# A change to a kernel

A Trainium2 kernel in raw Bass. Each change is traced through the code before it is run; then its result is given, and at the end why.

## The inputs

The reference program's inputs, by name, type and shape:

~~~text
x: float32 [8, 256, 256]
ctx_768: float32 [8, 120, 192]
L0_xattn_W_proj: float32 [192, 256]
L0_xattn_b_proj: float32 [256]
L0_xattn_g_state: float32 [256]
L0_xattn_beta_state: float32 [256]
L0_xattn_g_input: float32 [256]
L0_xattn_beta_input: float32 [256]
L0_xattn_g_out: float32 [256]
L0_xattn_beta_out: float32 [256]
L0_xattn_W_u: float32 [512, 256]
L0_xattn_b_u: float32 [256]
L0_xattn_W_r: float32 [512, 256]
L0_xattn_b_r: float32 [256]
L0_xattn_W_n: float32 [512, 256]
L0_xattn_b_n: float32 [256]
L1_xattn_ln1_g: float32 [256]
L1_xattn_ln1_b: float32 [256]
L1_xattn_a1_Wq: float32 [256, 1024]
L1_xattn_a1_Wk: float32 [256, 1024]
L1_xattn_a1_Wv: float32 [256, 1024]
L1_xattn_a1_Wo: float32 [1024, 256]
L1_xattn_a1_bo: float32 [256]
L1_xattn_ln2_g: float32 [256]
L1_xattn_ln2_b: float32 [256]
L1_xattn_a2_Wq: float32 [256, 1024]
L1_xattn_a2_Wk: float32 [192, 1024]
L1_xattn_a2_Wv: float32 [192, 1024]
L1_xattn_a2_Wo: float32 [1024, 256]
L1_xattn_a2_bo: float32 [256]
L1_xattn_ln3_g: float32 [256]
L1_xattn_ln3_b: float32 [256]
L1_xattn_ff_Wp: float32 [256, 2048]
L1_xattn_ff_bp: float32 [2048]
L1_xattn_ff_Wo: float32 [1024, 256]
L1_xattn_ff_bo: float32 [256]
~~~

## The kernel

This version passes the check below. Parts that the changes do not touch are left out, as marked.

~~~python
from collections import namedtuple
from contextlib import ExitStack
import concourse.bass as bass
from concourse import mybir
F32 = mybir.dt.float32
F32R = mybir.dt.float32r
ALU = mybir.AluOpType
ACT = mybir.ActivationFunctionType
AX = mybir.AxisListType
B, S, D = 8, 256, 256
SC, DC = 120, 192
HEADS, DH = 16, 64
PAIRS = HEADS // 2
FF = 1024
KT = D // 128
NT = S // 128
EPS = 1e-5
L0B = 2
# ... lines 19 to 24 stand in the diff
         "L1_xattn_ln1_g", "L1_xattn_ln1_b", "L1_xattn_ln2_g", "L1_xattn_ln2_b",
         "L1_xattn_ln3_g", "L1_xattn_ln3_b"]
NPC = KT * len(PCOLS) + 2 * FF // 128
ROWS = ["L0_xattn_b_proj", "L0_xattn_g_out", "L0_xattn_beta_out", "L1_xattn_a1_bo", "L1_xattn_a2_bo", "L1_xattn_ff_bo"]
WSETS = [["L0_xattn_W_proj", "L0_xattn_W_r", "L0_xattn_W_u", "L0_xattn_W_n"],
# ... lines 30 to 32 left out
KTILES = {"L0_xattn_W_proj": 2, "L0_xattn_W_r": 4, "L0_xattn_W_u": 4, "L0_xattn_W_n": 4,
# ... lines 34 to 36 left out
NCOL = {w: D if w.startswith("L0") or w.endswith("Wo") else 2 * FF if w.endswith("Wp") else HEADS * DH for w in KTILES}
WIDTH = {w: KTILES[w] * NCOL[w] for w in KTILES}
WCHUNKS = [-(-sum(WIDTH[w] for w in ws) // CH) for ws in WSETS]
HALF = CH // 2
AT = {"L0_xattn_W_proj": 0, "L0_xattn_W_r": 512, "L0_xattn_W_u": 1536, "L0_xattn_W_n": 2560,
# ... lines 42 to 57 stand in the diff
       columns(A2W + "q", 1), columns(A2W + "v", 1), whole(2, 6, 2048), whole(2, 7, 3072)] \
    + [whole(3, c, 4096 + c * CH) for c in range(4)] + [whole(3, 4, 0), whole(3, 5, 1024)]
Phase = namedtuple("Phase", "n cols gamma beta bias wo")
A1 = Phase(1, S, "L1_xattn_ln1_g", "L1_xattn_ln1_b", "L1_xattn_a1_bo", "L1_xattn_a1_Wo")
A2 = Phase(2, SC, "L1_xattn_ln2_g", "L1_xattn_ln2_b", "L1_xattn_a2_bo", "L1_xattn_a2_Wo")
FFN = Phase(3, 0, "L1_xattn_ln3_g", "L1_xattn_ln3_b", "L1_xattn_ff_bo", "L1_xattn_ff_Wo")
STEPS = 2 * B * PAIRS
# ... lines 65 to 80 left out
def build(nc, x, ctx_p, weights, params, rows, ident_in, x1_dram, x2_dram, x3_dram, out):
    es = ExitStack()
    with es:
        def sb(name, shape, dt=F32, where=es):
            return where.enter_context(nc.sbuf_tensor(name, shape, dt))
        def sem(name):
# ... lines 87 to 93 stand in the diff
        neg_half = sb("neg_half", [128, L0T])
        ve = sb("var_eps", [128, L0T])
        ve2 = sb("var_eps2", [128, L0T])
        negm = sb("neg_mean", [128, L0T])
# ... lines 98 to 116 left out
        with ExitStack() as l0:
            rb0 = sb("l0_rows_bc", [128, 3, D], where=l0)
            negmx = sb("l0_neg_mean_x", [128, L0T], where=l0)
            nmrx = sb("l0_neg_mean_rstd_x", [128, L0T], where=l0)
            x0 = sb("l0_x", [128, 2, L0T, D], where=l0)
            c0 = sb("l0_ctx", [SC, 2, L0B, D], where=l0)
            xTf = sb("l0_xT", [128, 2, KT, L0T * 128], where=l0)
# ... lines 124 to 130 stand in the diff
            tkh = sb("l0_tok_hi", [SC, L0B, D], F32R, where=l0)
            tkl = sb("l0_tok_lo", [SC, L0B, D], F32R, where=l0)
            nm0 = sb("l0_negmax", [128, L0T], where=l0)
            nms0 = sb("l0_negmax_scaled", [128, L0T], where=l0)
            sum0 = sb("l0_sum", [128, L0T], where=l0)
            e2 = sb("l0_eps_sum2", [128, L0T], where=l0)
            p0 = sb("l0_p", [128, L0T, SC], where=l0)
            pTh0 = sb("l0_pT_hi", [SC, L0T * 128], F32R, where=l0)
            pTl0 = sb("l0_pT_lo", [SC, L0T * 128], F32R, where=l0)
            rt = sb("l0_rhat", [128, L0T, D], where=l0)
            xh0 = sb("l0_xhat", [128, L0T, D], where=l0)
            psf = sb("l0_psT", [128, KT, L0T * 128], where=l0)
            psh = sb("l0_psT_hi", [128, KT, L0T * 128], F32R, where=l0)
            psl = sb("l0_psT_lo", [128, KT, L0T * 128], F32R, where=l0)
            inf = sb("l0_inT", [128, KT, L0T * 128], where=l0)
            inh = sb("l0_inT_hi", [128, KT, L0T * 128], F32R, where=l0)
            inl = sb("l0_inT_lo", [128, KT, L0T * 128], F32R, where=l0)
            tr = sb("l0_tanh_r", [128, KT, L0T * 128], where=l0)
            rph = sb("l0_rps_hi", [128, KT, L0T * 128], F32R, where=l0)
            rpl = sb("l0_rps_lo", [128, KT, L0T * 128], F32R, where=l0)
            tu = sb("l0_tanh_u", [128, KT, L0T * 128], where=l0)
            keep = sb("l0_keep", [128, KT, L0T * 128], where=l0)
            cand = sb("l0_cand", [128, KT, L0T * 128], where=l0)
            x1o = sb("l0_out", [128, L0T, D], where=l0)
        with ExitStack() as l1:
            xin = sb("x_in", [128, NT, D], where=l1)
            xhat = sb("xhat", [128, NT, D], where=l1)
            hf = xhat
            xb = sb("x_plus_bias", [128, 2, NT, D], where=l1)
            hh = sb("hT_hi", [128, 2, KT, S], F32R, where=l1)
            hl = sb("hT_lo", [128, 2, KT, S], F32R, where=l1)
            xo = sb("x_out", [128, NT, D], where=l1)
            with ExitStack() as att:
                qkh = sb("qkT_hi", [128, PAIRS, 2, S], F32R, where=att)
                qkl = sb("qkT_lo", [128, PAIRS, 2, S], F32R, where=att)
                vv = sb("v_hi_lo", [128, NT, HEADS * VW], F32R, where=att)
                p = sb("p", [128, 2, 2, NT * S], where=att)
                pTh = sb("pT_hi", [128, 2, 2, NT * S], F32R, where=att)
                pTl = sb("pT_lo", [128, 2, 2, NT * S], F32R, where=att)
                negmax = sb("negmax", [128, 2, NT, 2], where=att)
                expsum = sb("expsum", [128, 2, NT, 2], where=att)
                rs = sb("rsum", [128, 2, NT * 2], where=att)
                rT = sb("rsumT", [128, 2, S], where=att)
                ob = sb("oT_low_values", [128, S], where=att)
                of = sb("oT", [128, 2, S], where=att)
                on = sb("oT_scaled", [128, S], where=att)
                oh = sb("oT_hi", [128, PAIRS, S], F32R, where=att)
# ... lines 178 to 184 stand in the diff
            fu = p[:, 0, 1, :].rearrange("p (a n) -> p a n", a=2)
            fh = qkh[:, :, 0, :]
            fl = qkl[:, :, 0, :]
        bank = [es.enter_context(nc.psum_tensor(f"bank{i}", [128, 512], F32)) for i in range(8)]
# ... lines 189 to 193 left out
        staged = [sem(f"weights_staged{i}") for i in range(STAGES)]
        w_hi_ready = sem("w_hi_ready")
        w_ready = sem("w_ready")
        z = {n: sem("l0_" + n) for n in (
            "x_in0", "x_in1", "c_in0", "c_in1", "rows_in", "xT", "cT", "xT_full", "xT_hi", "xT_split", "cT_hi", "cT_split", "stats",
            "rstd", "xhat", "tokT", "tok", "tokT_hi", "tokT_split", "tok_full", "tok_hi", "tok_split", "scores",
            "negmax", "exp", "pT", "pT_hi", "pT_split", "routed", "rstats", "rrstd", "rhat", "psT", "ps_full",
            "ps_hi", "ps_split", "inT", "in_full", "in_hi", "in_split", "gate_r", "tanh_r", "rps", "rps_hi",
            "rps_split", "gate_u", "tanh_u", "kept", "gate_n", "cand", "new_step", "new", "new_tok", "ostats", "orstd",
            "ohat", "scaled", "out", "stored")}
# ... lines 204 to 210 stand in the diff
        def wcols(name, kt, lo_col, n):
            a = AT[name] + kt * NCOL[name] + lo_col
            return WH[:, a:a + n], WL[:, a:a + n]
        def load_weights(sp, first, last):
# ... lines 215 to 237 stand in the diff
            else:
                nc.vector.tensor_tensor(dst, src, hi, ALU.subtract).then_inc(w_ready, 1)
        def v_bank(b, c):
            return bank[7 if b < B or c == 0 else 3]
        def v_rows(b):
            return 128 if b < B else SC
        def v_src(b, c):
            return v_bank(b, c)[0:v_rows(b), :].rearrange("p (g e d) -> p g e d", g=4, e=2)
        def v_dst(b, c, low):
            part = vv[0:v_rows(b), c // 2, c % 2 * 4 * 2 * VW:(c % 2 + 1) * 4 * 2 * VW]
            part = part.rearrange("p (g s d) -> p g s d", g=4, s=4)
            return part[:, :, 1:3, :] if low else part[:, :, 0:4:3, :]
        def first_c():
            return bank[4][:, :].rearrange("p (k n) -> p k n", k=KT)[:, :, 0:L0B * SC]
        def first_tokT():
            return bank[4][:, :].rearrange("p (k n) -> p k n", k=KT)[:, :, 0:L0B * SC]
        def c_src():
            return bank[7][:, :].rearrange("p (k n) -> p k n", k=KT)[:, :, 0:SC]
        def k_bank(b, c):
            return bank[3 if c == 1 or b == B else 7]
        def k_src(b, c, e):
            return k_bank(b, c)[e * DH:(e + 1) * DH, 0:4 * SC].rearrange("p (g n) -> p g n", g=4)
# ... lines 260 to 267 left out
        def score_bank(G, e):
            return bank[(2 * G + e) % 3 if G < STEPS // 2 else G % 3]
        def scores_at(G, e, t):
            if G < STEPS // 2:
                return score_bank(G, e)[:, t * S:(t + 1) * S]
            return score_bank(G, e)[:, t * S + e * SC:t * S + (e + 1) * SC]
        def cols_of(G):
            return S if G < STEPS // 2 else SC
# ... lines 276 to 279 left out
        def _(sp):
            for a in (z, y):
                sp.sem_inc(a["stored"], 16)
            def batches(dram, first, n):
                return dram[bass.ds(first, n), :, :].rearrange("b (t p) d -> p (b t) d", p=128)
            def load_x(it):
                if it >= 2:
                    sp.wait_ge(z["xT"], it - 1)
                    sp.wait_ge(z["xhat"], it - 1)
                sp.dma_start(x0[:, it % 2, :, :], batches(x, it * L0B, L0B)).then_inc(z[f"x_in{it % 2}"], 16)
            def load_c(it):
# ... lines 291 to 297 stand in the diff
            load_c(0)
            sp.dma_start(ident[:, :], ident_in).then_inc(consts_in, 16)
            load_x(0)
            sp.dma_start(pp[:, :], params).then_inc(consts_in, 16)
            load_weights(sp, 0, 1)
            for i in range(len(ROWS)):
                sp.dma_start(row(ROWS[i]), rows[i:i + 1, :].partition_broadcast(128)).then_inc(z["rows_in"], 16)
            load_weights(sp, 1, STAGES)
            load_x(1)
            load_c(1)
            load_weights(sp, STAGES, 12 - STAGES)
# ... lines 309 to 312 left out
            load_weights(sp, 12 - STAGES, 12)
            for it in range(NI):
                store_first(it)
            sp.wait_ge(z["stored"], 16 * (NI + 1))
            source = (x1_dram, x2_dram, x3_dram)
            result = (x2_dram, x3_dram, out)
            def load(b):
                if b >= 1:
                    sp.wait_ge(y["xb"], b)
                    sp.wait_ge(y["xhat"], b * NT)
                if b >= B:
                    sp.wait_ge(y["stored"], 16 * (b - B + 2))
                sp.dma_start(xin[:, :, :], batches(source[b // B], b % B, 1)).then_inc(y["in"], 16)
# ... lines 326 to 343 stand in the diff
                    sp.dma_start(rT[e * DH:(e + 1) * DH, G % 2, :], sums_dram[G % 2, e:e + 1, :].partition_broadcast(DH)
                                 ).then_inc(y["rT"], 16)
            load(0)
            load_context(B)
# ... lines 348 to 354 stand in the diff
                    load(b + 2)
                if i == 5 and B < b + 2 < 2 * B:
                    load_context(b + 2)
                if b == 1 and i < 4:
                    load_weights(sp, 12 + i, 13 + i)
                if b == B - 1 and i >= 2 and i < 6:
                    load_weights(sp, 14 + i, 15 + i)
                if b == B + 1 and i < 4:
# ... lines 363 to 368 stand in the diff
                    load(b + 2)
                store(b)
            sp.wait_ge(y["stored"], 16 * (3 * B + 1))
        @block.gpsimd
        def _(pool):
            nc.gpsimd.memset(neg_half[:, :], -0.5).then_inc(neg_half_ready, 1)
            pool.wait_ge(neg_half_ready, 1)
            def scale_and_shift(inv, var, shift, nm, stats, done, it):
                pool.wait_ge(stats, it + 1)
                nc.gpsimd.tensor_tensor(inv[:, :], var[:, :], neg_half[:, :], ALU.pow).then_inc(done, 1)
                pool.wait_ge(done, 2 * it + 1)
                nc.gpsimd.tensor_tensor(shift[:, :], nm[:, :], inv[:, :], ALU.mult).then_inc(done, 1)
# ... lines 381 to 388 left out
            def gain_out(it):
# ... lines 390 to 392 left out
                nc.gpsimd.tensor_tensor(x1o[:, :, :], x1o[:, :, :],
                                        row("L0_xattn_g_out").unsqueeze(1).broadcast_to([128, L0T, D]),
                                        ALU.mult).then_inc(z["scaled"], 1)
                pool.wait_ge(z["scaled"], it + 1)
                nc.gpsimd.tensor_tensor(x1o[:, :, :], x1o[:, :, :],
                                        row("L0_xattn_beta_out").unsqueeze(1).broadcast_to([128, L0T, D]),
# ... lines 399 to 434 left out
            def split_o(G):
                pool.wait_ge(y["o_sum"], G + 1)
                pool.wait_ge(y["rT"], 32 * (G + 1))
                if G >= 1:
                    pool.wait_ge(y["o_lo"], G)
                nc.gpsimd.tensor_tensor(on[:, :].rearrange("p (t q) -> p t q", t=NT),
                                        of[:, G % 2, :].rearrange("p (t q) -> p t q", t=NT),
                                        rT[:, G % 2, :].rearrange("p (q t) -> p t q", t=NT),
                                        ALU.mult).then_inc(y["o_norm"], 1)
                pool.wait_ge(y["o_norm"], G + 1)
                nc.gpsimd.tensor_tensor(oh[:, G % PAIRS, :], on[:, :], ones[:, :], ALU.mult).then_inc(y["o_hi"], 1)
                pool.wait_ge(y["o_hi"], G + 1)
                nc.gpsimd.tensor_tensor(ol[:, G % PAIRS, :], on[:, :], oh[:, G % PAIRS, :].bitcast(F32),
                                        ALU.subtract).then_inc(y["o_lo"], 1)
# ... lines 449 to 467 left out
        def _(act):
# ... lines 469 to 478 left out
            def hi_context(it):
                act.wait_ge(z["cT"], it + 1)
                nc.scalar.copy(cTh[:, :, :], first_c()).then_inc(z["cT_hi"], 1)
# ... lines 482 to 496 left out
            def hi_pT(it):
                act.wait_ge(z["pT"], it + 1)
                nc.scalar.copy(pTh0[:, :], bank[2][0:SC, :]).then_inc(z["pT_hi"], 1)
# ... lines 500 to 596 left out
            def round_context(b):
                act.wait_ge(y["cT"], b - B + 1)
                nc.scalar.copy(ch[:, :, :], c_src()).then_inc(y["cT_hi"], 1)
# ... lines 600 to 609 left out
            def round_pT(G):
                r, n = (128, NT * S) if cols_of(G) == S else (SC, S)
                for e in range(2):
                    act.wait_ge(y["pT"], 2 * G + e + 1)
                    nc.scalar.copy(pTh[0:r, G % 2, e, 0:n], bank[4 + e][0:r, 0:n]).then_inc(y["pT_hi"], 1)
            def copy_low_values(G):
                act.wait_ge(y["o"], G + 1)
                if G >= 1:
                    act.wait_ge(y["o_sum"], G)
                nc.scalar.copy(ob[0:DH, :], bank[6][DH:128, 0:S])
                nc.scalar.copy(ob[DH:128, :], bank[6][0:DH, S:2 * S]).then_inc(y["o_low"], 1)
# ... lines 621 to 668 left out
            def step_cross(G):
# ... lines 670 to 690 left out
                if b == B and i in (3, 4):
                    act.wait_ge(y["wo"], B)
# ... lines 693 to 696 left out
            def feed_forward(b):
                it = b - 2 * B
                for j in range(FF // 128):
                    act.wait_ge(y["up"], it * 8 + j + 1)
                    if 8 * it + j >= 2:
                        act.wait_ge(y["glu"], it * 8 + j - 1)
                    nc.scalar.activation(gl[:, j % 2, :], bank[j % 4][:, S:2 * S], ACT.Gelu,
                                         bias=pp[:, NPC - 8 + j:NPC - 7 + j]).then_inc(y["gelu"], 1)
# ... lines 705 to 712 left out
            def round_f(it, j):
                act.wait_ge(y["glu"], it * 8 + j + 1)
# ... lines 715 to 727 left out
            for G in range(STEPS // 2):
                step_self(G)
            for G in range(STEPS // 2, STEPS):
# ... lines 731 to 734 left out
        def _(dve):
            dve.wait_ge(consts_in, 16 * 2)
            def statistics(src, dst, n, sm, base):
                for t in range(n):
                    nc.vector.bn_stats(st6[:, t, :], src(t)).then_inc(sm, 1)
                dve.wait_ge(sm, base + n)
                apart(dve)
                for t in range(n):
                    nc.vector.bn_aggr(dst[:, t, :], st6[:, t, :]).then_inc(sm, 1)
                dve.wait_ge(sm, base + 2 * n)
                for t in range(n):
                    nc.vector.tensor_scalar(dst[:, t, 1:2], dst[:, t, 1:2], EPS, None, ALU.add).then_inc(sm, 1)
            def normalise(dst, src, stat, inv, n, done):
                for t in range(n):
                    nc.vector.tensor_scalar(dst(t), src(t), stat[:, t, 0:1], inv[:, t:t + 1],
                                            ALU.subtract, ALU.mult).then_inc(done, 1)
            steps = 0
            def moments(src, dst):
                nonlocal steps
                for t in range(L0T):
                    last = nc.vector.bn_stats(st6[:, t, :], src(t))
# ... lines 756 to 758 left out
                for t in range(L0T):
                    last = nc.vector.bn_aggr(dst[:, t, :], st6[:, t, :])
# ... lines 761 to 770 left out
            def lo_xT(it):
                for kt in range(KT):
                    dve.wait_ge(z["xT_hi"], KT * it + kt + 1)
                    last = nc.vector.tensor_tensor(xTl[:, kt, :], bank[(5, 0)[kt]][:, :], xTh[:, kt, :].bitcast(F32),
                                                   ALU.subtract)
# ... lines 776 to 783 stand in the diff
                    last = nc.vector.scalar_tensor_tensor(out=tTl[:, m, :], in0=first_tokT()[:, m, :],
                                                          scalar=pcol("L0_xattn_b_proj", m),
                                                          in1=tTh[:, m, :].bitcast(F32), op0=ALU.add, op1=ALU.subtract)
                last.then_inc(z["tokT_split"], 1)
            def full_tokens(it):
# ... lines 789 to 791 left out
                nc.vector.tensor_tensor(tkf[:, :, :], bank[4][0:SC, :].rearrange("p (b n) -> p b n", b=L0B),
                                        row("L0_xattn_b_proj")[0:SC].unsqueeze(1).broadcast_to([SC, L0B, D]),
                                        ALU.add).then_inc(z["tok_full"], 1)
            def lo_tokens(it):
                dve.wait_ge(z["tok_hi"], it + 1)
                nc.vector.tensor_tensor(tkl[:, :, :], tkf[:, :, :], tkh[:, :, :].bitcast(F32),
                                        ALU.subtract).then_inc(z["tok_split"], 1)
            def max_first(it):
# ... lines 800 to 803 left out
                nc.vector.tensor_scalar(nms0[:, :], nm0[:, :], D ** -0.5, None, ALU.mult).then_inc(z["negmax"], 1)
            def lo_pT(it):
                dve.wait_ge(z["pT_hi"], it + 1)
                nc.vector.tensor_tensor(pTl0[:, :], bank[2][0:SC, :], pTh0[:, :].bitcast(F32),
                                        ALU.subtract).then_inc(z["pT_split"], 1)
            def lo_state(it):
                for kt in range(KT):
                    dve.wait_ge(z["ps_hi"], KT * it + kt + 1)
                    last = nc.vector.tensor_tensor(psl[:, kt, :], psf[:, kt, :], psh[:, kt, :].bitcast(F32),
                                                   ALU.subtract)
                last.then_inc(z["ps_split"], 1)
            def lo_routed(it):
                for kt in range(KT):
                    dve.wait_ge(z["in_hi"], KT * it + kt + 1)
                    last = nc.vector.tensor_tensor(inl[:, kt, :], inf[:, kt, :], inh[:, kt, :].bitcast(F32),
                                                   ALU.subtract)
                last.then_inc(z["in_split"], 1)
            def routed_stats(it):
# ... lines 822 to 828 left out
                moments(lambda t: bank[(1, 3)[t // 2]][:, t % 2 * D:(t % 2 + 1) * D], mv2)
                nc.vector.tensor_scalar(negm2[:, :], mv2[:, :, 0], -1.0, None, ALU.mult)
                nc.vector.tensor_tensor(ve2[:, :], mv2[:, :, 1], e2[:, :], ALU.add).then_inc(z["rstats"], 1)
            def out_stats(it):
# ... lines 833 to 835 left out
                moments(lambda t: bank[(1, 3)[t // 2]][:, t % 2 * D:(t % 2 + 1) * D], mv)
                nc.vector.tensor_scalar(negm[:, :], mv[:, :, 0], -1.0, None, ALU.mult)
                nc.vector.tensor_scalar(ve[:, :], mv[:, :, 1], 4.0 * EPS, None, ALU.add).then_inc(z["ostats"], 1)
            def first_layer(it):
# ... lines 840 to 855 left out
                for m in range(KT):
                    dve.wait_ge(z["rps_hi"], it * KT + m + 1)
                    nc.vector.scalar_tensor_tensor(out=rpl[:, m, :], in0=tr[:, m, :], scalar=0.5,
                                                   in1=rph[:, m, :].bitcast(F32), op0=ALU.mult,
                                                   op1=ALU.subtract).then_inc(z["rps_split"], 1)
# ... lines 861 to 879 left out
                for m in range(KT):
# ... lines 881 to 885 left out
                    nc.vector.tensor_tensor(cand[:, m, :], cand[:, m, :], keep[:, m, :], ALU.subtract
# ... lines 887 to 917 left out
            def prepare_lo(b):
                dve.wait_ge(y["h_hi"], b + 1)
                nc.vector.tensor_tensor(hl[:, b % 2, :, :], hf[:, :, :], hh[:, b % 2, :, :].bitcast(F32),
# ... lines 921 to 928 stand in the diff
                    for e in range(2):
                        nc.vector.tensor_reduce(negmax[:, G % 2, :, e],
                                                score_bank(G, e)[:, :].rearrange("p (t n) -> p t n", t=NT),
# ... lines 932 to 935 left out
                        score_bank(G, 0)[:, :].rearrange("p (t n) -> p t n", t=NT)[:, :, 0:2 * SC]
                        .rearrange("p t (e n) -> p t e n", e=2), AX.X, ALU.max, negate=True
                    ).then_inc(y["negmax"], 2)
# ... lines 939 to 945 stand in the diff
                r, n = (128, NT * S) if cols_of(G) == S else (SC, S)
                for e in range(2):
                    dve.wait_ge(y["pT_hi"], 2 * G + e + 1)
                    nc.vector.tensor_tensor(pTl[0:r, G % 2, e, 0:n], bank[4 + e][0:r, 0:n],
                                            pTh[0:r, G % 2, e, 0:n].bitcast(F32),
                                            ALU.subtract).then_inc(y["pT_lo"], 1)
            def add_low_values(G):
                dve.wait_ge(y["o_low"], G + 1)
                if G >= 2:
                    dve.wait_ge(y["o_norm"], G - 1)
                nc.vector.tensor_tensor(of[0:DH, G % 2, :], bank[6][0:DH, 0:S], ob[0:DH, :], ALU.add)
                nc.vector.tensor_tensor(of[DH:128, G % 2, :], bank[6][DH:128, S:2 * S], ob[DH:128, :], ALU.add
                                        ).then_inc(y["o_sum"], 1)
            def residual(b):
                dve.wait_ge(y["xb"], b + 1)
                dve.wait_ge(y["stored"], 16 * (b + 1))
                if b < 2 * B:
                    dve.wait_ge(y["wo"], b + 1)
                else:
                    dve.wait_ge(y["down"], 8 * (b - 2 * B + 1))
                for t in range(NT):
                    acc = bank[7][:, t * D:(t + 1) * D] if b < 2 * B else bank[7 - t][:, 0:D]
                    last = nc.vector.tensor_tensor(xo[:, t, :], acc, xb[:, b % 2, t, :], ALU.add)
                last.then_inc(y["out"], 1)
            def self_low(b, g):
                dve.wait_ge(y["qk_hi"], products_until(b, g))
                nc.vector.tensor_tensor(qkl[:, g, :, :], qk_src(), qkh[:, g, :, :].bitcast(F32),
                                        ALU.subtract).then_inc(y["qk_lo"], 1)
            def keys_low(b, c):
                dve.wait_ge(y["qk_hi"], key_product(b, c))
                for e in range(2):
                    last = nc.vector.tensor_tensor(k_dst(kdl, c, e), k_src(b, c, e), k_dst(kdh, c, e).bitcast(F32),
                                                   ALU.subtract)
                last.then_inc(y["qk_lo"], 1)
            def queries_low(b, c):
                dve.wait_ge(y["qk_hi"], query_product(b, c))
                nc.vector.tensor_tensor(qkl[:, 2 * c:2 * c + 2, 0, :], q_src(b, c),
                                        qkh[:, 2 * c:2 * c + 2, 0, :].bitcast(F32),
                                        ALU.subtract).then_inc(y["qk_lo"], 1)
            def values_low(b, c):
                dve.wait_ge(y["v_hi"], value_product(b, c))
                nc.vector.tensor_tensor(v_dst(b, c, True), v_src(b, c), v_dst(b, c, False).bitcast(F32),
                                        ALU.subtract).then_inc(y["v_lo"], 1)
# ... lines 989 to 1077 left out
            def f_low(it, j):
                dve.wait_ge(y["f_hi"], it * 8 + j + 1)
                nc.vector.tensor_tensor(fl[:, j, :], fu[:, j % 2, :], fh[:, j, :].bitcast(F32),
                                        ALU.subtract).then_inc(y["f_lo"], 1)
            def feed_forward(b):
                it = b - 2 * B
                for j in range(FF // 128):
                    dve.wait_ge(y["gelu"], it * 8 + j + 1)
                    if 8 * it + j >= 2:
                        dve.wait_ge(y["f_lo"], it * 8 + j - 1)
                    nc.vector.scalar_tensor_tensor(out=fu[:, j % 2, :], in0=bank[j % 4][:, 0:S],
                                                   scalar=pp[:, NPC - 16 + j:NPC - 15 + j], in1=gl[:, j % 2, :],
                                                   op0=ALU.add, op1=ALU.mult).then_inc(y["glu"], 1)
                    if j >= 1:
                        f_low(it, j - 1)
                    if it == 0 and j == 1:
                        add_low_values(STEPS - 1)
# ... lines 1095 to 1121 left out
            for G in range(STEPS // 2):
                step_self(G)
            for G in range(STEPS // 2, STEPS):
# ... lines 1125 to 1128 left out
        def _(pe):
            def product(dst, terms):
                n = len(terms)
                for i, ((lh, ll), (rh, rl)) in enumerate(terms):
                    nc.tensor.matmul(dst, lh, rh, start=(i == 0), stop=False)
                    nc.tensor.matmul(dst, lh, rl, start=False, stop=False)
# ... lines 1135 to 1140 stand in the diff
                    pe.wait_ge(z["ps_full"], KT * it)
                for t in range(L0T):
                    for kt in range(KT):
                        last = nc.tensor.transpose(bank[(5, 0)[kt]][:, t * 128:(t + 1) * 128],
# ... lines 1145 to 1151 stand in the diff
                    for kt in range(KT):
                        last = nc.tensor.transpose(bank[4][:, kt * 256 + c * SC:kt * 256 + (c + 1) * SC],
                                                   c0[:, it % 2, c, kt * 128:(kt + 1) * 128], ident[0:SC, 0:SC])
                last.then_inc(z["cT"], 1)
# ... lines 1156 to 1172 stand in the diff
                pe.wait_ge(z["tokT_split"], it + 1)
                if it >= 1:
                    pe.wait_ge(z["pT_split"], it)
                for t in range(L0T):
                    tt, cc = slice(t * 128, (t + 1) * 128), slice(t // NT * SC, (t // NT + 1) * SC)
                    last = product(bank[2][:, t * 128:t * 128 + SC],
                                   [((xTh[:, kt, tt], xTl[:, kt, tt]), (tTh[:, kt, cc], tTl[:, kt, cc]))
                                    for kt in range(KT)])
                last.then_inc(z["scores"], 1)
            def first_pT(it):
# ... lines 1183 to 1185 left out
                last.then_inc(z["pT"], 1)
            def first_routed(it):
# ... lines 1188 to 1193 left out
                for t in range(L0T):
                    tt = slice(t * 128, (t + 1) * 128)
                    last = product(bank[(1, 3)[t // 2]][:, t % 2 * D:(t % 2 + 1) * D],
                                   [((pTh0[:, tt], pTl0[:, tt]), (tkh[:, t // NT, :], tkl[:, t // NT, :]))])
                last.then_inc(z["routed"], 1)
            def state_T(it):
# ... lines 1200 to 1203 left out
                for t in range(L0T):
                    for kt in range(KT):
                        last = nc.tensor.transpose(bank[(5, 0)[kt]][:, t * 128:(t + 1) * 128],
                                                   xh0[:, t, kt * 128:(kt + 1) * 128], ident[:, :])
# ... lines 1208 to 1215 left out
            def new_T(it):
                pe.wait_ge(z["new"], KT * (it + 1))
                pe.wait_ge(z["in_full"], KT * min(it + 2, NI))
                for t in range(L0T):
                    for kt in range(KT):
                        last = nc.tensor.transpose(
                            bank[(1, 3)[t // 2]][:, t % 2 * D + kt * 128:t % 2 * D + (kt + 1) * 128],
# ... lines 1223 to 1284 left out
            def prepare(b, bk):
                pe.wait_ge(y["xhat"], NT * (b + 1))
                for t in range(NT):
                    for kt in range(KT):
                        last = nc.tensor.transpose(bank[bk][:, kt * S + t * 128:kt * S + (t + 1) * 128],
# ... lines 1290 to 1296 stand in the diff
                last.then_inc(y["cT"], 1)
            def scores(G):
                b, g = divmod(G, PAIRS)
                if 1 <= G < STEPS // 2:
                    pe.wait_ge(y["exp"], 2 * G - 1)
                if G >= STEPS // 2:
                    pe.wait_ge(y["exp"], max(STEPS, 2 * G - 4))
# ... lines 1304 to 1306 left out
                for t in range(NT):
                    tt = slice(t * 128, (t + 1) * 128)
                    if b < B:
                        for n, (lhs, rhs) in enumerate(((qkh, qkh), (qkh, qkl), (qkl, qkh))):
# ... lines 1311 to 1315 left out
                    else:
                        last = product(score_bank(G, 0)[:, t * S:t * S + 2 * SC],
                                       [((qkh[:, g, 0, tt], qkl[:, g, 0, tt]), (kdh[:, g, :], kdl[:, g, :]))])
                last.then_inc(y["scores"], 1)
            def transpose_p(G):
                cols = cols_of(G)
                for e in range(2):
                    pe.wait_ge(y["exp"], 2 * G + e + 1)
                    if G >= 1:
                        pe.wait_ge(y["pT_lo"], 2 * G + e - 1)
# ... lines 1326 to 1331 left out
                    last.then_inc(y["pT"], 1)
            def weighted_values(G):
# ... lines 1334 to 1336 left out
                if G >= 1:
                    pe.wait_ge(y["o_sum"], G)
                pe.wait_ge(y["pT_lo"], 2 * G + 2)
                pe.wait_ge(y["v_lo"], values_until(b, g))
                for e in range(2):
                    dst = bank[6][:, e * S:(e + 1) * S]
                    for j in range(tiles):
                        vs = vv[0:r, j, (2 * g + e) * VW:(2 * g + e + 1) * VW]
                        pc = slice(j * S, (j + 1) * S)
                        nc.tensor.matmul(dst, vs, pTh[0:r, G % 2, e, pc], start=(j == 0), stop=False)
                        last = nc.tensor.matmul(dst, vs, pTl[0:r, G % 2, e, pc], start=False, stop=(j == tiles - 1))
                last.then_inc(y["o"], 1)
            def project_out(b, first, last_g):
# ... lines 1350 to 1356 left out
                for g in range(first, last_g):
                    pe.wait_ge(y["o_lo"], b * PAIRS + g + 1)
                    for t in range(NT):
                        tt = slice(t * 128, (t + 1) * 128)
                        wh, wl = wcols(phase_of(b).wo, g, 0, D)
                        dst = bank[7][:, t * D:(t + 1) * D]
                        nc.tensor.matmul(dst, oh[:, g, tt], wh, start=(g == 0 and t == 0), stop=False)
                        nc.tensor.matmul(dst, oh[:, g, tt], wl, start=False, stop=False)
                        last = nc.tensor.matmul(dst, ol[:, g, tt], wh, start=False,
                                                stop=(g == PAIRS - 1 and t == NT - 1))
                if last_g == PAIRS:
                    last.then_inc(y["wo"], 1)
            def hidden(b):
                return [(hh[:, b % 2, kt, :], hl[:, b % 2, kt, :]) for kt in range(KT)]
            def project_self(b, g):
# ... lines 1372 to 1377 left out
                for i, w in enumerate((A1W + "q", A1W + "k")):
                    last = product(bank[3][:, i * S:(i + 1) * S],
                                   [(wcols(w, kt, g * 128, 128), h[kt]) for kt in range(KT)])
                last.then_inc(y["qk"], 1)
            def project_values(b, c):
                if value_product(b, c) >= 2:
                    pe.wait_ge(y["v_lo"], value_product(b, c) - 1)
                if b < B:
# ... lines 1386 to 1390 left out
                    left = [(hh[:, b % 2, kt, tt], hl[:, b % 2, kt, tt]) for kt in range(KT)]
                else:
                    pe.wait_ge(y["cT_lo"], b - B + 1)
                    pe.wait_ge(y["qk_lo"], (query_product(b, 0) if b == B else key_product(b, 0)) if c == 0
# ... lines 1395 to 1404 stand in the diff
                    pe.wait_ge(y["qk_lo"], key_product(b, c) - 1)
# ... lines 1406 to 1414 stand in the diff
                if c == 0:
                    pe.wait_ge(y["v_lo"], values_until(b - 1, 7))
                else:
                    pe.wait_ge(y["qk_lo"], query_product(b, c) - 1)
# ... lines 1419 to 1421 left out
                for g in range(2):
                    last = product(q_bank(b, c)[:, g * S:(g + 1) * S],
                                   [(wcols(A2W + "q", kt, (2 * c + g) * 128, 128), h[kt]) for kt in range(KT)])
# ... lines 1425 to 1461 left out
            def step_cross(G):
                b, i = divmod(G, PAIRS)
                more = b + 1 < 2 * B
                if G + 1 < STEPS:
# ... lines 1466 to 1494 left out
            def feed_forward(b):
# ... lines 1496 to 1499 left out
                for j in range(FF // 128):
                    if 8 * it + j >= 4:
                        pe.wait_ge(y["glu"], it * 8 + j - 3)
# ... lines 1503 to 1506 left out
                    last.then_inc(y["up"], 1)
# ... lines 1508 to 1520 left out
            def down(it, j):
                pe.wait_ge(y["f_lo"], it * 8 + j + 1)
                for t in range(NT):
                    tt = slice(t * 128, (t + 1) * 128)
                    wh, wl = wcols("L1_xattn_ff_Wo", j, 0, D)
                    dst = bank[7 - t][:, 0:D]
# ... lines 1527 to 1532 left out
            pe.wait_ge(y["cT_lo"], 1)
# ... lines 1534 to 1546 left out
def kernel(**inputs):
# ... lines 1548 to 1555 left out
        kt = -(-k // 128)
# ... lines 1557 to 1560 left out
    for ws, n in zip(WSETS, WCHUNKS):
        packed = _np.zeros((128, n * CH), f32)
        at = 0
# ... lines 1564 to 1584 left out
~~~

## The check

Each version is built for the chip and then run in the instruction-level simulator with its race detector on. The run must end, and the outputs must be finite and agree with the reference within bounds. A version can fail by a data race, a semaphore race, a deadlock, NaN or inf, wrong values, a read of memory that it has not written, or a refusal by the build. The simulator fills memory that was never written with NaN and refuses most reads of bytes that still belong to an earlier tile.

## Change 1, to the kernel above

~~~diff
--- before.py
+++ after.py
@@ -19,6 +19,7 @@
 L0T = L0B * NT
 CH = 1024
 STAGES = 4
+RC = DC - 128
 VW = 2 * DH
 PCOLS = ["L0_xattn_g_state", "L0_xattn_beta_state", "L0_xattn_g_input", "L0_xattn_beta_input",
          "L0_xattn_b_u", "L0_xattn_b_r", "L0_xattn_b_n", "L0_xattn_b_proj",
@@ -42,16 +43,21 @@
       "L1_xattn_a1_Wv": 0, "L1_xattn_a1_Wo": 2048, "L1_xattn_a1_Wq": 4096, "L1_xattn_a1_Wk": 6144,
       "L1_xattn_a2_Wv": 0, "L1_xattn_a2_Wo": 2048, "L1_xattn_a2_Wq": 4096, "L1_xattn_a2_Wk": 6144,
       "L1_xattn_ff_Wp": 4096, "L1_xattn_ff_Wo": 0}
+A1W, A2W = "L1_xattn_a1_W", "L1_xattn_a2_W"
 Unit = namedtuple("Unit", "src at width half scaled")
 def whole(phase, chunk, at):
     c = sum(WCHUNKS[:phase]) + chunk
-    return Unit(((c, 0), (c, HALF)), at, CH, 0, False)
+    return Unit(((c, 0, HALF, 0, False), (c, HALF, HALF, HALF, False)), at, CH, 0, False)
 def columns(name, half):
     phase = [name in ws for ws in WSETS].index(True)
     c = sum(WCHUNKS[:phase]) + 2 * WSETS[phase].index(name)
-    return Unit(((c, half * HALF), (c + 1, half * HALF)), AT[name], 2 * CH, half, name.endswith("Wq"))
-A1W, A2W = "L1_xattn_a1_W", "L1_xattn_a2_W"
-UNITS = [whole(0, c, c * CH) for c in range(4)] \
+    twice = name in (A2W + "k", A2W + "v")
+    return Unit(((c, half * HALF, HALF, 0, False), (c + 1, half * HALF, HALF, HALF, twice)),
+                AT[name], 2 * CH, half, name.endswith("Wq"))
+def staged_until(n):
+    return sum(16 * sum(1 + twice for *_, twice in UNITS[m].src) for m in range(n % STAGES, n + 1, STAGES))
+FIRST = Unit(((0, 0, D, 0, False), (0, D, D, D, True), (0, 2 * D, HALF, HALF, False)), 0, CH, 0, False)
+UNITS = [FIRST] + [whole(0, c, c * CH) for c in range(1, 4)] \
     + [columns(A1W + "q", 0), columns(A1W + "k", 0), columns(A1W + "q", 1), columns(A1W + "k", 1)] \
     + [columns(A1W + "v", 0), columns(A1W + "v", 1), whole(1, 6, 2048), whole(1, 7, 3072)] \
     + [columns(A2W + "v", 0), columns(A2W + "k", 0), columns(A2W + "q", 0), columns(A2W + "k", 1),
@@ -87,7 +93,7 @@
             return es.enter_context(nc.semaphore(name))
         WH = sb("w_hi", [128, 8 * CH], F32R)
         WL = sb("w_lo", [128, 8 * CH], F32R)
-        stage = sb("w_stage", [128, STAGES, 2, HALF])
+        stage = sb("w_stage", [128, STAGES, CH])
         pp = sb("params_pp", [128, NPC])
         rb = sb("rows_bc", [128, 3, D])
         ident = sb("ident", [128, 128])
@@ -124,7 +130,7 @@
             xTh = sb("l0_xT_hi", [128, KT, L0T * 128], F32R, where=l0)
             xTl = sb("l0_xT_lo", [128, KT, L0T * 128], F32R, where=l0)
             cTh = sb("l0_cT_hi", [128, KT, L0B * SC], F32R, where=l0)
-            cTl = sb("l0_cT_lo", [128, KT, L0B * SC], F32R, where=l0)
+            cTl = sb("l0_cT_lo", [128, L0B * SC], F32R, where=l0)
             tTh = sb("l0_tokT_hi", [128, KT, L0B * SC], F32R, where=l0)
             tTl = sb("l0_tokT_lo", [128, KT, L0B * SC], F32R, where=l0)
             tkf = sb("l0_tok", [SC, L0B, D], where=l0)
@@ -178,7 +184,7 @@
                 ol = sb("oT_lo", [128, PAIRS, S], F32R, where=att)
                 cin = sb("ctx_in", [SC, D], where=att)
                 ch = sb("cT_hi", [128, KT, SC], F32R, where=att)
-                cl = sb("cT_lo", [128, KT, SC], F32R, where=att)
+                cl = sb("cT_lo", [128, SC], F32R, where=att)
             kdh = qkh[:, :, 1, 0:2 * SC]
             kdl = qkl[:, :, 1, 0:2 * SC]
             gl = p[:, 0, 0, :].rearrange("p (a n) -> p a n", a=2)
@@ -204,7 +210,7 @@
         y = {n: sem("l1_" + n) for n in (
             "in", "xb", "stats", "rstd", "xhat", "hT", "h_full", "h_hi", "h_split", "out", "stored", "c_in", "cT",
             "cT_hi", "cT_lo", "qk", "qk_hi", "qk_lo", "v", "v_hi", "v_lo", "scores", "negmax", "exp", "rsum",
-            "rsum_row", "rT", "pT", "pT_hi", "pT_lo", "o", "o_low", "o_sum", "o_norm", "o_hi", "o_lo", "wo", "up", "gelu", "glu",
+            "rsum_row0", "rsum_row1", "rT", "pT", "pT_hi", "pT_lo", "o", "o_low", "o_sum", "o_norm", "o_hi", "o_lo", "wo", "up", "gelu", "glu",
             "f_hi", "f_lo", "down")}
         NI = B // L0B
         sums_dram = nc.dram_tensor("rsums_dram", (2, 2, S), F32, kind="Internal").ap()
@@ -215,23 +221,28 @@
             for n in range(first, last):
                 if n >= STAGES:
                     sp.wait_ge(w_ready, n - STAGES + 1)
-                for i, (c, col) in enumerate(UNITS[n].src):
-                    sp.dma_start(stage[:, n % STAGES, i, :], weights[c][:, col:col + HALF]).then_inc(staged[n % STAGES], 16)
+                for c, col, width, at, twice in UNITS[n].src:
+                    dst, src, done = stage[:, n % STAGES, at:at + width], weights[c][:, col:col + width], staged[n % STAGES]
+                    if twice:
+                        sp.dma_start(dst[0:RC, :], src[0:RC, :]).then_inc(done, 16)
+                        sp.dma_start(dst[RC:2 * RC, :], src[0:RC, :]).then_inc(done, 16)
+                    else:
+                        sp.dma_start(dst, src).then_inc(done, 16)
         def unit_of(buf, n):
             u = UNITS[n]
             part = buf[:, u.at:u.at + u.width].rearrange("p (a n) -> p a n", a=2)
             return part[:, :, u.half * HALF:(u.half + 1) * HALF]
         def weights_hi(act, n):
-            act.wait_ge(staged[n % STAGES], 32 * (n // STAGES + 1))
-            src, dst = stage[:, n % STAGES, :, :], unit_of(WH, n)
+            act.wait_ge(staged[n % STAGES], staged_until(n))
+            src, dst = stage[:, n % STAGES, :].rearrange("p (a n) -> p a n", a=2), unit_of(WH, n)
             if UNITS[n].scaled:
                 nc.scalar.mul(dst, src, DH ** -0.5).then_inc(w_hi_ready, 1)
             else:
                 nc.scalar.copy(dst, src).then_inc(w_hi_ready, 1)
         def weights_lo(dve, n):
-            dve.wait_ge(staged[n % STAGES], 32 * (n // STAGES + 1))
+            dve.wait_ge(staged[n % STAGES], staged_until(n))
             dve.wait_ge(w_hi_ready, n + 1)
-            src, dst, hi = stage[:, n % STAGES, :, :], unit_of(WL, n), unit_of(WH, n).bitcast(F32)
+            src, dst, hi = stage[:, n % STAGES, :].rearrange("p (a n) -> p a n", a=2), unit_of(WL, n), unit_of(WH, n).bitcast(F32)
             if UNITS[n].scaled:
                 nc.vector.scalar_tensor_tensor(out=dst, in0=src, scalar=DH ** -0.5, in1=hi,
                                                op0=ALU.mult, op1=ALU.subtract).then_inc(w_ready, 1)
@@ -291,7 +302,8 @@
                 if it >= 2:
                     sp.wait_ge(z["cT"], it - 1)
                 csrc = ctx_p[bass.ds(it * L0B, L0B), :, :].rearrange("b s d -> s b d")
-                sp.dma_start(c0[:, it % 2, :, :], csrc).then_inc(z[f"c_in{it % 2}"], 16)
+                sp.dma_start(c0[:, it % 2, :, 0:DC], csrc[:, :, 0:DC]).then_inc(z[f"c_in{it % 2}"], 16)
+                sp.dma_start(c0[:, it % 2, :, DC:D], csrc[:, :, 128:DC]).then_inc(z[f"c_in{it % 2}"], 16)
             def store_first(it):
                 sp.wait_ge(z["out"], it + 1)
                 sp.dma_start(batches(x1_dram, it * L0B, L0B), x1o[:, :, :]).then_inc(z["stored"], 16)
@@ -326,18 +338,20 @@
             def load_context(b):
                 if b > B:
                     sp.wait_ge(y["cT"], b - B)
-                sp.dma_start(cin[:, :], ctx_p[bass.ds(b - B, 1), :, :].rearrange("b s d -> (b s) d")
-                             ).then_inc(y["c_in"], 16)
+                csrc = ctx_p[bass.ds(b - B, 1), :, :].rearrange("b s d -> (b s) d")
+                sp.dma_start(cin[:, 0:DC], csrc[:, 0:DC]).then_inc(y["c_in"], 16)
+                sp.dma_start(cin[:, DC:D], csrc[:, 128:DC]).then_inc(y["c_in"], 16)
             def store(b):
                 sp.wait_ge(y["out"], b + 1)
                 sp.dma_start(batches(result[b // B], b % B, 1), xo[:, :, :]).then_inc(y["stored"], 16)
-            def spread_sums(G):
+            def send_sums(G):
                 sp.wait_ge(y["rsum"], G + 1)
                 if G >= 2:
                     sp.wait_ge(y["rT"], 32 * (G - 1))
                 sp.dma_start(sums_dram[G % 2, :, :].rearrange("e (q t) -> q e t", t=NT),
-                             rs[:, G % 2, :].rearrange("q (e t) -> q e t", e=2)).then_inc(y["rsum_row"], 16)
-                sp.wait_ge(y["rsum_row"], 16 * (G + 1))
+                             rs[:, G % 2, :].rearrange("q (e t) -> q e t", e=2)).then_inc(y[f"rsum_row{G % 2}"], 16)
+            def spread_sums(G):
+                sp.wait_ge(y[f"rsum_row{G % 2}"], 16 * (G // 2 + 1))
                 if G >= 2:
                     sp.wait_ge(y["o_norm"], G - 1)
                 for e in range(2):
@@ -348,7 +362,9 @@
             load(1)
             for G in range(STEPS):
                 b, i = divmod(G, PAIRS)
-                spread_sums(G)
+                send_sums(G)
+                if G >= 1:
+                    spread_sums(G - 1)
                 if i == 3 and b >= 1:
                     store(b - 1)
                 if i == 4:
@@ -363,6 +379,8 @@
                     load_weights(sp, 20 + i, 21 + i)
                 if b == 2 * B - 1 and i in (6, 7):
                     load_weights(sp, 18 + i, 19 + i)
+            sp.wait_ge(y["rT"], 32 * (STEPS - 1))
+            spread_sums(STEPS - 1)
             store(2 * B - 1)
             for b in range(2 * B, 3 * B):
                 if b + 2 < 3 * B:
@@ -776,8 +794,9 @@
                 last.then_inc(z["xT_split"], 1)
             def lo_context(it):
                 dve.wait_ge(z["cT_hi"], it + 1)
-                nc.vector.tensor_tensor(cTl[:, :, :], first_c(), cTh[:, :, :].bitcast(F32),
-                                        ALU.subtract).then_inc(z["cT_split"], 1)
+                nc.vector.tensor_tensor(cTl[:, :], first_c()[:, 0, :], cTh[:, 0, :].bitcast(F32), ALU.subtract)
+                nc.vector.tensor_tensor(cTh[RC:2 * RC, 1, :], first_c()[RC:2 * RC, 1, :],
+                                        cTh[RC:2 * RC, 1, :].bitcast(F32), ALU.subtract).then_inc(z["cT_split"], 1)
             def lo_tokensT(it):
                 dve.wait_ge(z["tokT_hi"], it + 1)
                 for m in range(KT):
@@ -921,8 +940,9 @@
                                         ALU.subtract).then_inc(y["h_split"], 1)
             def context_low(b):
                 dve.wait_ge(y["cT_hi"], b - B + 1)
-                nc.vector.tensor_tensor(cl[:, :, :], c_src(), ch[:, :, :].bitcast(F32),
-                                        ALU.subtract).then_inc(y["cT_lo"], 1)
+                nc.vector.tensor_tensor(cl[:, :], c_src()[:, 0, :], ch[:, 0, :].bitcast(F32), ALU.subtract)
+                nc.vector.tensor_tensor(ch[RC:2 * RC, 1, :], c_src()[RC:2 * RC, 1, :],
+                                        ch[RC:2 * RC, 1, :].bitcast(F32), ALU.subtract).then_inc(y["cT_lo"], 1)
             def row_max(G):
                 dve.wait_ge(y["scores"], G + 1)
                 if cols_of(G) == S:
@@ -939,7 +959,7 @@
             def inverse_sums(G):
                 dve.wait_ge(y["exp"], 2 * G + 2)
                 if G >= 2:
-                    dve.wait_ge(y["rsum_row"], 16 * (G - 1))
+                    dve.wait_ge(y[f"rsum_row{G % 2}"], 16 * (G // 2))
                 nc.vector.reciprocal(rs[:, G % 2, :].rearrange("p (e t) -> p e t", e=2), expsum[:, G % 2, :, :].rearrange("p t e -> p e t")
                                      ).then_inc(y["rsum"], 1)
             def pT_low(G):
@@ -1135,6 +1155,12 @@
                     last = nc.tensor.matmul(dst, ll, rh, start=False, stop=(i == n - 1))
                 return last
             pe.wait_ge(consts_in, 16 * 2)
+            def context_product(dst, w, x, weights_stay):
+                (wh0, wl0), (wh1, wl1), (xh0, xl0, x1) = *w, x
+                pairs = ((wh0, xh0), (wh0, xl0), (wl0, xh0), (wh1, x1), (wl1, x1))
+                for i, (a, c) in enumerate(pairs):
+                    last = nc.tensor.matmul(dst, *((a, c) if weights_stay else (c, a)), start=(i == 0), stop=(i == 4))
+                return last
             def first_xT(it):
                 pe.wait_ge(z[f"x_in{it % 2}"], 16 * (it // 2 + 1))
                 if it >= 1:
@@ -1145,7 +1171,7 @@
                                                    x0[:, it % 2, t, kt * 128:(kt + 1) * 128], ident[:, :])
                 last.then_inc(z["xT"], 1)
             def first_cT(it):
-                pe.wait_ge(z[f"c_in{it % 2}"], 16 * (it // 2 + 1))
+                pe.wait_ge(z[f"c_in{it % 2}"], 32 * (it // 2 + 1))
                 if it >= 1:
                     pe.wait_ge(z["tok_full"], it)
                 for c in range(L0B):
@@ -1156,17 +1182,17 @@
             def first_tokensT(it):
                 pe.wait_ge(z["cT_split"], it + 1)
                 for m in range(KT):
-                    last = product(bank[4][:, m * 256:m * 256 + L0B * SC],
-                                   [(wcols("L0_xattn_W_proj", kt, m * 128, 128), (cTh[:, kt, :], cTl[:, kt, :]))
-                                    for kt in range(KT)])
+                    last = context_product(bank[4][:, m * 256:m * 256 + L0B * SC],
+                                           [wcols("L0_xattn_W_proj", kt, m * 128, 128) for kt in range(KT)],
+                                           (cTh[:, 0, :], cTl[:, :], cTh[:, 1, :]), True)
                 last.then_inc(z["tokT"], 1)
             def first_tokens(it):
                 pe.wait_ge(z["tokT_split"], it + 1)
                 for c in range(L0B):
                     cc = slice(c * SC, (c + 1) * SC)
-                    last = product(bank[4][0:SC, c * D:(c + 1) * D],
-                                   [((cTh[:, kt, cc], cTl[:, kt, cc]), wcols("L0_xattn_W_proj", kt, 0, D))
-                                    for kt in range(KT)])
+                    last = context_product(bank[4][0:SC, c * D:(c + 1) * D],
+                                           [wcols("L0_xattn_W_proj", kt, 0, D) for kt in range(KT)],
+                                           (cTh[:, 0, cc], cTl[:, cc], cTh[:, 1, cc]), False)
                 last.then_inc(z["tok"], 1)
             def first_scores(it):
                 pe.wait_ge(z["xT_split"], it + 1)
@@ -1290,7 +1316,7 @@
                                                    xhat[:, t, kt * 128:(kt + 1) * 128], ident[:, :])
                 last.then_inc(y["hT"], 1)
             def context(b):
-                pe.wait_ge(y["c_in"], 16 * (b - B + 1))
+                pe.wait_ge(y["c_in"], 32 * (b - B + 1))
                 for kt in range(KT):
                     last = nc.tensor.transpose(bank[7][:, kt * 256:kt * 256 + SC], cin[:, kt * 128:(kt + 1) * 128],
                                                ident[0:SC, 0:SC])
@@ -1395,10 +1421,13 @@
                                else query_product(b, 3))
                     if b == B:
                         pe.wait_ge(w_ready, (13, 18)[c])
-                    left = [(ch[:, kt, :], cl[:, kt, :]) for kt in range(KT)]
-                name = (A1W if b < B else A2W) + "v"
-                product(v_bank(b, c)[0:v_rows(b), :],
-                        [(left[kt], wcols(name, kt, c % 2 * 512, 512)) for kt in range(KT)]).then_inc(y["v"], 1)
+                w = [wcols((A1W if b < B else A2W) + "v", kt, c % 2 * 512, 512) for kt in range(KT)]
+                dst = v_bank(b, c)[0:v_rows(b), :]
+                if b < B:
+                    last = product(dst, list(zip(left, w)))
+                else:
+                    last = context_product(dst, w, (ch[:, 0, :], cl[:, :], ch[:, 1, :]), False)
+                last.then_inc(y["v"], 1)
             def project_keys(b, c):
                 pe.wait_ge(y["cT_lo"], b - B + 1)
                 if c == 1 or b == B:
@@ -1406,9 +1435,9 @@
                 if b == B:
                     pe.wait_ge(w_ready, (14, 16)[c])
                 for g in range(4):
-                    last = product(k_bank(b, c)[:, g * SC:(g + 1) * SC],
-                                   [(wcols(A2W + "k", kt, (4 * c + g) * 128, 128), (ch[:, kt, :], cl[:, kt, :]))
-                                    for kt in range(KT)])
+                    last = context_product(k_bank(b, c)[:, g * SC:(g + 1) * SC],
+                                           [wcols(A2W + "k", kt, (4 * c + g) * 128, 128) for kt in range(KT)],
+                                           (ch[:, 0, :], cl[:, :], ch[:, 1, :]), True)
                 last.then_inc(y["qk"], 1)
             def project_queries(b, c):
                 pe.wait_ge(y["h_split"], b + 1)
~~~

### Trace

1. The diff in order.
- Constants: `RC = DC - 128` = 64.
- `Unit.src` gains width, offset and a `twice` flag. `staged_until` and `FIRST` are new. `A1W, A2W` moves up.
- `stage` becomes `[128, 4, 1024]`.
- `cTl` and `cl` lose their kt dimension.
- Semaphore `rsum_row` becomes `rsum_row0` and `rsum_row1`.
- `load_weights`, `weights_hi` and `weights_lo` use the new tuples.
- `load_c` and `load_context` issue two DMAs each.
- `spread_sums` is split into `send_sums` and a later `spread_sums`; the SP loop follows.
- `lo_context` and `context_low` become two ops, the second writing `cTh` or `ch` rows 64:128. `inverse_sums` waits on a parity semaphore.
- PE: `context_product`, waits of 32 on `c_in`, and new calls for tokens, keys and values (banks 4, 7, 3).

2. Algebra. Context columns 0:192 go to `c0[..., 0:192]`, and columns 128:192 again to 192:256. After the kt=1 transpose, partitions 0:64 and 64:128 hold the same x. ACT rounds all of it into `cTh`; DVE then replaces rows 64:128 by x - hi. With weight rows 0:64 repeated at 64:128, `(wh1, x1)` gives Wh·(xhi+xlo) and `(wl1, x1)` gives Wl·(xhi+xlo). The kt=0 part keeps its three terms. The result is the old product plus a tiny lo·lo term. Values agree.

3. Do the repeated weight rows land under the right kt? `FIRST` copies columns 0:256 to 0, 256:512 twice to 256, and 512:1024 to 512. `W_proj` is at 0, is 512 wide and has `NCOL` 256, so kt=1 is exactly 256:512. For A2 k and v, chunk c is kt=0 and c+1 is kt=1 (1024 columns each), and only the second has `twice`. `dst[0:RC, :]` and `dst[RC:2 * RC, :]` fill 0:64 and 64:128, all 128 rows, so no byte of a stage stays unwritten. A2 q is not repeated, as it multiplies h. Closed.

4. Staging counts. Unit 0 issues 4 DMAs, 64 increments; `staged_until(0)` sums 1+2+1 = 4, giving 64. Unit 4 on stage 0 adds 2, so 96; unit 8 makes 128; unit 12 (A2 v half 0, one single and one double) adds 48, so 176. `load_weights` issues n only after `w_ready >= n - 3`, and the DVE op behind that increment waited for the full count of n-4. Only one unit's increments are ever in flight per semaphore, so partial completions cannot meet a wait. `stage[:, k, :].rearrange("p (a n) -> p a n", a=2)` gives the old 2 by 512 view. `UNITS` is read by `staged_until` only at call time, after its definition.

5. Context loads. `first_cT(0)` and `first_cT(1)` each wait for 32 on their own semaphore, `first_cT(2)` for 64. `load_c(2)` waits `z["cT"] >= 1`, hence after the first 32 were consumed. `load_context(B+1)` waits `y["cT"] >= 1`, and `context(B)` waited 32. The two destinations, 0:192 and 192:256, are disjoint and cover all 256 columns. `ctx_p` is at least 256 wide, since the old load filled D columns, so 128:192 is in bounds.

6. New DVE operands. `first_c()[:, 0, :]`, `cTh[:, 0, :]` and `cTl[:, :]` are each [128, 240]. The second op reads bank 4 and `cTh` at partitions 64:128 and writes those same `cTh` elements as F32R, elementwise in place. Only one tensor input is in PSUM, as the Trainium skill's PSUM page demands, and every start is partition 64. Could the single increment fire before the first op completes? That page says VectorE's queue is strict FIFO, and the second op does not read the first's output. PE readers then see both results after `cT_split` or `cT_lo`. Closed by the increment on the last op.

7. Who else touches `cTh` or `ch`? ACT writes them before `cT_hi`, which DVE awaits. PE readers wait: `first_tokensT` on `cT_split`, `project_values` and `project_keys` on `cT_lo`. For the next `it`, `first_cT` waits `tok_full >= it`, behind `first_tokens`, before bank 4 and then `cTh` are rewritten. The reuse of `ch` goes through the same `cT`, then `cT_hi` chain that protected `cl`; lines guarding keys and values against the next `context` are partly left out, and the new DVE write comes no earlier than ACT's write of the same bytes. A new unordered pair is not shown.

8. `context_product` shapes. With weights stationary: lhsT [128, 128], rhs [128, 240] or [128, 120]. Without: lhsT [128, 120], rhs [128, 256] or [128, 512]. Outputs are one bank at most. `start` is on i = 0, `stop` on i = 4, and groups in one bank run one after another, so a later group's clearing of bits does no harm to a finished one. `dst` in `project_values` for b >= B is 120 rows. F32R operands are written as F32R by ACT or DVE.

9. Sums, ordering. SP issues send 0; send 1, spread 0; send 2 (waits rT >= 32), spread 1; send 3 (waits 64), spread 2. At send G only spreads up to G-2 have been issued, so 32·(G-1) means all of them are complete. Thus spread G-1 starts with no earlier spread in flight, and `split_o`'s 32·(G+1) is unambiguous. The tail has `wait_ge(y["rT"], 32 * (STEPS - 1))` before the last spread. On the row semaphores, send G+2 follows spread G, which waited row G; G = 4 waits 16·3 on parity 0, made by sends 0, 2, 4. `inverse_sums(4)` waits 32, sends 0 and 2. `rT` slot reuse keeps `o_norm >= G - 1`. No race here.

10. Sums, progress. The reciprocal for G now gates spread G-1. Does anything on the way to `rsum` G need `o_norm` or `o_lo` of G-1? `add_low_values(G)` waits `o_norm >= G - 1`, that is `split_o(G-2)`, hence spread G-2, hence `rsum` G-1. That is behind, not ahead. `inverse_sums(G)` needs `exp`, fed by `scores(G)`, and those printed waits name no `o_lo`.

11. SP blockers now stand before spread G: `store(b-1)` at i = 3 needs `wo` of b-1, whose last group's spread went out at (b, 0); `load(b+2)` at i = 4 needs `xhat` of b+1, with spreads through (b, 3) issued. DVE may pass `add_low_values(b, 5)` before it would need spread (b, 4). `load_weights(25, 26)` at the last step needs `w_ready` 22; the weights of `up`, units 20 to 23, belong before the feed-forward, where `add_low_values(127)` itself waits only for `split_o(125)`. The step order of Pool, PE and DVE is left out, so a cycle cannot be excluded there, but no printed wait forms one.

12. Space shrinks slightly, `stage` is the same size, and semaphores rise by one: about 59 in `z` and about 48 in `y` with a handful more, under the 256 on the core, of which some are reserved.

13. Weighing: counts, shapes, writes and ordering all close. The riskiest new access is the in-place DVE write of `cTh[RC:2 * RC, 1, :]`, closed by `dve.wait_ge(z["cT_hi"], it + 1)` and by the increment on that op. The remaining doubt is a cycle through the one-step-later spread in the unprinted step orders. The forecast is a pass, with deadlock the main alternative.

Verdict before the run: it passes the check (chance of passing: 80 in 100).

### Result

The version passed the check. It also gave the right result on a Trainium2 chip.

## Why change 1 passed

A near version failed with a semaphore race:

~~~text
SemaphoreRace: SP (I-134) waits for semaphore $195 l1_rsum_row >= 16, which can be met by SP (I-130) (incremented it to 16) and also by SP (I-132) (incremented it to 32): on hardware the wait may pass after either.
~~~

From that version to this one:

~~~diff
--- before.py
+++ after.py
@@ -211,5 +211,5 @@
             "in", "xb", "stats", "rstd", "xhat", "hT", "h_full", "h_hi", "h_split", "out", "stored", "c_in", "cT",
             "cT_hi", "cT_lo", "qk", "qk_hi", "qk_lo", "v", "v_hi", "v_lo", "scores", "negmax", "exp", "rsum",
-            "rsum_row", "rT", "pT", "pT_hi", "pT_lo", "o", "o_low", "o_sum", "o_norm", "o_hi", "o_lo", "wo", "up", "gelu", "glu",
+            "rsum_row0", "rsum_row1", "rT", "pT", "pT_hi", "pT_lo", "o", "o_low", "o_sum", "o_norm", "o_hi", "o_lo", "wo", "up", "gelu", "glu",
             "f_hi", "f_lo", "down")}
         NI = B // L0B
@@ -350,7 +350,7 @@
                     sp.wait_ge(y["rT"], 32 * (G - 1))
                 sp.dma_start(sums_dram[G % 2, :, :].rearrange("e (q t) -> q e t", t=NT),
-                             rs[:, G % 2, :].rearrange("q (e t) -> q e t", e=2)).then_inc(y["rsum_row"], 16)
+                             rs[:, G % 2, :].rearrange("q (e t) -> q e t", e=2)).then_inc(y[f"rsum_row{G % 2}"], 16)
             def spread_sums(G):
-                sp.wait_ge(y["rsum_row"], 16 * (G + 1))
+                sp.wait_ge(y[f"rsum_row{G % 2}"], 16 * (G // 2 + 1))
                 if G >= 2:
                     sp.wait_ge(y["o_norm"], G - 1)
@@ -380,4 +380,5 @@
                 if b == 2 * B - 1 and i in (6, 7):
                     load_weights(sp, 18 + i, 19 + i)
+            sp.wait_ge(y["rT"], 32 * (STEPS - 1))
             spread_sums(STEPS - 1)
             store(2 * B - 1)
@@ -959,5 +960,5 @@
                 dve.wait_ge(y["exp"], 2 * G + 2)
                 if G >= 2:
-                    dve.wait_ge(y["rsum_row"], 16 * (G - 1))
+                    dve.wait_ge(y[f"rsum_row{G % 2}"], 16 * (G // 2))
                 nc.vector.reciprocal(rs[:, G % 2, :].rearrange("p (e t) -> p e t", e=2), expsum[:, G % 2, :, :].rearrange("p t e -> p e t")
                                      ).then_inc(y["rsum"], 1)
~~~

The easiest place to break was the pipelined row sums. `send_sums(G)` now goes out before `spread_sums(G - 1)`, so two row DMAs, G-1 and G, can be in flight together. With one shared `rsum_row`, the wait for 16 in `spread_sums(0)` could be met by increments of either send. The near version's message says so: SP I-134 waits for `l1_rsum_row >= 16`, met by I-130 or by I-132; likely sends 0 and 1, since the message names only ids. The Trainium skill's DMA page gives the rule: a DMA's engines finish independently, so two DMAs in flight need one semaphore each where a wait counts only one of them.

Here the increment goes to `y[f"rsum_row{G % 2}"]` and the wait is `16 * (G // 2 + 1)`. Sends G and G+2 share a semaphore, but SP issues send G+2 only after `spread_sums(G)` has waited for send G, so only one is in flight per semaphore. `inverse_sums` follows with `16 * (G // 2)`: for G = 4 that is 32, sends 0 and 2.

`rT` stays single. Inside the loop, send G waits `32 * (G - 1)` before spread G-1 adds more; after the loop `sp.wait_ge(y["rT"], 32 * (STEPS - 1))` does it for the last spread. The near version lacked that line; its message does not reach so far, so that fault alone is not run.

The trace in hindsight. The forecast was right. Step 9 decided it: parity row semaphores, one send in flight on each, and the added `rT` wait before the last spread; its counts of 48 for send 4 and 32 for `inverse_sums(4)` recount correctly. Step 13 instead ranked the in-place `cTh` write as riskiest, while the near version failed at the row sums.

Step 12 is false on `y`: "about 59 in `z` and about 48 in `y`"; the printed lists hold 59 and 44 names. The total stays under the 256 on the core, of which some are reserved, by the names printed.

Steps 7, 10 and 11 left `ch` reuse and step orders partly on left-out lines; the pass settles the deadlock doubt for this version in the simulator, and the chip run gave the right result.

To carry over. When a DMA and its wait are moved apart so that a second DMA on the same semaphore is issued before the first is waited for, check that each in-flight slot has its own semaphore or that each wait counts every DMA in flight on it, and recount every wait on it, the tail after the loop included.
